# A change to a kernel

A Trainium2 kernel in raw Bass. Each change is traced through the code before it is run; then its result is given, and at the end why.

## The inputs

The reference program's inputs, by name, type and shape:

~~~text
x: float32 [6250, 128]
src: int32 [200000]
dst: int32 [200000]
L0_gnn_kernel: float32 [256, 128]
L0_gnn_bias: float32 [128]
L1_gnn_Wq: float32 [128, 128]
L1_gnn_bq: float32 [128]
L1_gnn_Wk: float32 [128, 128]
L1_gnn_bk: float32 [128]
L1_gnn_Wv: float32 [128, 128]
L1_gnn_bv: float32 [128]
L1_gnn_gamma: float32 [128]
L1_gnn_beta: float32 [128]
~~~

## The kernel

This version passes the check below. Parts that the changes do not touch are left out, as marked.

~~~python
from contextlib import ExitStack
import numpy as np
import concourse.bass as bass
from concourse import mybir
P = 128
FP32 = mybir.dt.float32
BF16 = mybir.dt.bfloat16
I32 = mybir.dt.int32
ALU = mybir.AluOpType
ACT = mybir.ActivationFunctionType
AX = mybir.AxisListType
N_NODES = 6250
N_EDGES = 200000
D = 128
HEADS = 8
HEAD_DIM = D // HEADS
W = D + HEADS
COLS = -(-N_EDGES // P)
SLOTS = COLS * P
FULL_TILES = N_EDGES // P
TAIL_EDGES = N_EDGES - FULL_TILES * P
NODE_TILES = -(-N_NODES // P)
NODE_SLOTS = NODE_TILES * P
LAST_NODES = N_NODES - (NODE_TILES - 1) * P
PAD_SRC = NODE_SLOTS - 1
LO = 64
LO_BITS = LO.bit_length() - 1
HI = NODE_SLOTS // LO
OFF_TABLE = 1 << 20
G = 4
GROUPS = -(-COLS // G)
GA = 12
STEPS_A = -(-COLS // GA)
ROW_GROUPS = 4
ROW_EDGES = ROW_GROUPS * G * P
SCATTER_SEMS = 4
J = 16
BLOCKS = -(-COLS // J)
RING0 = 4
RING1 = 3
NT = 4
NODE_STEPS = -(-NODE_TILES // NT)
CT = 512 // W
CROSS_STEPS = -(-NODE_TILES // CT)
class Count:
    def __init__(self, sem):
        self.sem, self.n = sem, 0
    def inc(self, ins, by=1):
        ins.then_inc(self.sem, by)
        self.n += by
        return self.n
def build(nc, x, src, dst, k0, b0, wq, bq, wk, bk, wv, bv, gamma, beta, out):
    def sb(name, shape, dt):
        return nc.sbuf_tensor(name, shape, dt).__enter__()
    def sbp(phase, name, shape, dt):
        return phase.enter_context(nc.sbuf_tensor(name, shape, dt))
    def sem(name):
        return nc.semaphore(name).__enter__()
    dram = lambda name, shape, dt: nc.dram_tensor(name, shape, dt, kind="Internal").ap()
# ... lines 60 to 66 left out
    bank = [nc.psum_tensor(f"bank{i}", [P, 512], FP32).__enter__() for i in range(8)]
    ident = sb("ident", [P, P], FP32)
# ... lines 69 to 71 left out
    earlier = sb("earlier", [P, G * P], BF16)
    before = sb("before", [HI, HI], FP32)
    ones = sb("ones", [P, P], FP32)
# ... lines 75 to 77 left out
    xs = sb("xs", [P, NODE_TILES, D], FP32)
    hs = sb("hs", [P, NODE_TILES, D], FP32)
    bnd = sb("bnd", [P, 2, NODE_TILES], FP32)
    deg = sb("deg", [P, NODE_TILES], FP32)
    has = sb("has", [P, NODE_TILES], FP32)
    rcnt = sb("rcnt", [P, NODE_TILES], FP32)
    tmpn = sb("tmpn", [P, NODE_TILES], FP32)
    end_i = sb("end_i", [P, NODE_TILES], I32)
    start_i = sb("start_i", [P, NODE_TILES], I32)
    lastn = sb("lastn", [P, NODE_TILES], FP32)
# ... lines 88 to 98 left out
    k0_s = sb("k0_s", [P, 2, D], FP32)
    wn = sb("wn", [P, 3, D], FP32)
    wT = sb("wT", [P, 3, D], FP32)
    brow = sb("brow", [1, 4, D], FP32)
    gam = sb("gam", [P, D], FP32)
    bet = sb("bet", [P, D], FP32)
    s_ld = sem("s_ld")
    s_clr = sem("s_clr")
    s_wl = sem("s_wl")
    s_wt = sem("s_wt")
    s_wTr = sem("s_wTr")
    def after(v, c, n=None):
        v.wait_ge(c.sem, c.n if n is None else n)
    with nc.Block() as block:
        c_pool = Count(sem("s_const"))
        @block.sync
        def _(sp):
            for i, w in enumerate((wq, wk, wv)):
                sp.dma_start(wn[:, i, :], w).then_inc(s_wl, 16)
            sp.dma_start(k0_s[:, :, :], k0.rearrange("(t p) f -> p t f", p=P)).then_inc(s_wl, 16)
            for i, b in enumerate((b0, bq, bk, bv)):
                sp.dma_start(brow[0:1, i, :], b.rearrange("(a n) -> a n", a=1)).then_inc(s_wl, 16)
            for t, b in ((gam, gamma), (bet, beta)):
                sp.dma_start(t[:, :], b.rearrange("(a n) -> a n", a=1).to_broadcast([P, D]))\
                  .then_inc(s_wl, 16)
            sp.wait_ge(s_wl, 16 * 10)
        @block.gpsimd
        def _(g):
            c_pool.inc(g.memset(ident[:, :], 0.0))
            c_pool.inc(g.memset(ones[:, :], 1.0))
            c_pool.inc(g.memset(earlier[:, :], 1.0))
            c_pool.inc(g.memset(before[:, :], 1.0))
            c_pool.inc(g.memset(nxt_i[:, :], -1))
            c_pool.inc(g.iota(iota_free[:, :], pattern=[[1, P]], base=0, channel_multiplier=0,
                              allow_small_or_imprecise_dtypes=True))
            c_pool.inc(g.iota(iota_hi[:, :, :], pattern=[[1, HI], [0, GA]], base=0, channel_multiplier=0,
                              allow_small_or_imprecise_dtypes=True))
            c_pool.inc(g.iota(tile_base[:, :], pattern=[[P, NODE_TILES]], base=0, channel_multiplier=0,
                              allow_small_or_imprecise_dtypes=True))
            after(g, c_pool)
            c_pool.inc(g.affine_select(out=ident[:, :], in_=ident[:, :], compare_op=ALU.not_equal,
                                       fill=1.0, base=0, pattern=[[-1, P]], channel_multiplier=1))
            e = earlier[:, (G - 1) * P:G * P]
            c_pool.inc(g.affine_select(out=e, in_=e, compare_op=ALU.is_gt, fill=0.0, base=0,
                                       pattern=[[-1, P]], channel_multiplier=1))
            c_pool.inc(g.affine_select(out=before[:, :], in_=before[:, :], compare_op=ALU.is_gt,
                                       fill=0.0, base=0, pattern=[[1, HI]], channel_multiplier=-1))
            after(g, c_pool)
            c_pool.inc(g.tensor_copy(identb[:, :], ident[:, :]))
            after(g, c_pool)
# ... lines 149 to 156 left out
    with ExitStack() as phase:
        pairs = sbp(phase, "pairs", [P, COLS, 2], I32)
        nat = sbp(phase, "nat", [P, 2, -(-COLS // P), P], I32)
        natf = sbp(phase, "natf", [P, 2, -(-COLS // P), P], FP32)
        src_f = sbp(phase, "src_f", [P, COLS], FP32)
        part_i = sbp(phase, "part_i", [P, COLS], I32)
        hi_b = sbp(phase, "hi_b", [P, COLS], BF16)
        lo_b = sbp(phase, "lo_b", [P, COLS], BF16)
        within = sbp(phase, "within", [P, COLS], FP32)
# ... lines 166 to 179 left out
        RC = -(-COLS // P)
        tail_rows = FULL_TILES - (RC - 1) * P
        s_nat = sem("s_nat")
        s_clear = sem("s_clear")
        s_natf = sem("s_natf")
        s_tr = sem("s_tr")
        s_trfree = sem("s_trfree")
        s_oha = sem("s_oha")
        s_ha = sem("s_ha")
        s_tot = sem("s_tot")
        s_ro = sem("s_ro")
# ... lines 191 to 211 left out
        with nc.Block() as block:
# ... lines 213 to 249 left out
            def _(v):
                c = Count(sem("s_v1"))
                v.memset(nat[:, 0, :, :], PAD_SRC).then_inc(s_clear, 1)
                v.memset(nat[:, 1, :, :], 0).then_inc(s_clear, 1)
                v.memset(xs[:, NODE_TILES - 1, :], 0.0).then_inc(s_clr, 1)
                v.wait_ge(s_nat, 16 * 6)
                v.wait_ge(s_clear, 2)
                for i in range(2):
                    v.tensor_copy(natf[:, i, :, :], nat[:, i, :, :]).then_inc(s_natf, 1)
                for k in range(2 * RC):
                    i, r = k % 2, k // 2
                    m = min(P, COLS - r * P)
                    v.wait_ge(s_tr, k + 1)
                    t = bank[k % 4][:, 0:m]
                    if i == 0:
                        c.inc(v.tensor_copy(src_f[:, r * P:r * P + m], t))
                    v.tensor_copy(pairs[:, r * P:r * P + m, i], t).then_inc(s_trfree, 1)
                v.wait_ge(s_trfree, 2 * RC)
                c.inc(v.tensor_scalar(out=part_i[:, :], in0=pairs[:, :, 0], scalar1=LO_BITS, scalar2=None,
                                      op0=ALU.arith_shift_right))
                after(v, c)
                c.inc(v.tensor_copy(hi_b[:, :], part_i[:, :]))
                after(v, c)
                c.inc(v.tensor_scalar(out=part_i[:, :], in0=pairs[:, :, 0], scalar1=LO - 1, scalar2=None,
                                      op0=ALU.bitwise_and))
                after(v, c)
                c.inc(v.tensor_copy(lo_b[:, :], part_i[:, :]))
                after(v, c)
                def one_hot(out, numbers, t0, m):
                    n = out.shape[1]
                    return v.tensor_tensor(out=out[:, :, 0:m], in0=iota_hi[:, 0:n, 0:m],
                                           in1=numbers[:, t0:t0 + m].unsqueeze(1).to_broadcast([P, n, m]),
                                           op=ALU.is_equal)
# ... lines 283 to 388 left out
            def _(t):
                for i in range(3):
                    ins = t.transpose(bank[7][:, i * P:(i + 1) * P], wn[:, i, :], ident[:, :])
                ins.then_inc(s_wt, 1)
                for k in range(2 * RC):
                    i, r = k % 2, k // 2
                    m = min(P, COLS - r * P)
                    t.wait_ge(s_natf, 2)
                    if k >= 4:
                        t.wait_ge(s_trfree, k - 3)
                    t.transpose(bank[k % 4][:, 0:m], natf[0:m, i, r, :], ident[0:m, 0:m]).then_inc(s_tr, 1)
                for k in range(STEPS_A):
                    m = min(GA, COLS - k * GA)
                    t.wait_ge(s_oha, 2 * k + 2)
                    for i in range(m):
                        ins = t.matmul(bank[6][0:HI, 0:LO], oh_hi_a[:, k % 2, :, i], oh_lo_a[:, k % 2, :, i],
                                       start=(k == 0 and i == 0), stop=(k * GA + i == COLS - 1))
                    ins.then_inc(s_ha, 1)
                t.wait_ge(s_wTr, 1)
                t.wait_ge(s_tot, 1)
                t.matmul(bank[7][0:HI, 0:1], before[:, :], scan[:, LO - 1:LO], start=True, stop=True)\
                 .then_inc(s_ro, 1)
                def count(g):
                    m = tiles_of(g)
                    t.wait_ge(s_oh, 2 * g + 2)
                    if g >= 2:
                        t.wait_ge(s_ht, g - 1)
                        t.wait_ge(s_tb, g - 1)
                    bb = bank[g % 2][:, :].bitcast(BF16)
                    for i in range(m):
                        ins = t.transpose(bb[0:HI, i * P:(i + 1) * P], oh_hi[:, g % 2, :, i], identb[:, :])
                    ins.then_inc(s_pt, 1)
                    for i in range(m):
                        ins = t.matmul(bank[2 + g % 2][0:HI, 0:LO], oh_hi[:, g % 2, :, i],
                                       oh_lo[:, g % 2, :, i], start=(i == 0), stop=(i == m - 1))
                    ins.then_inc(s_hg, 1)
                count(0)
                for g in range(GROUPS):
                    if g + 1 < GROUPS:
                        count(g + 1)
                    t.wait_ge(s_ht, g + 1)
                    t.wait_ge(s_tb, g)
                    if g >= 2:
                        t.wait_ge(s_pick, g - 1)
                    for i in range(tiles_of(g)):
                        ins = t.matmul(bank[4 + g % 2][:, i * LO:(i + 1) * LO],
                                       oh_hiT[:, g % 2, i * P:(i + 1) * P], table[:, g % 2, :],
                                       start=True, stop=True)
                    ins.then_inc(s_lk, 1)
            @block.scalar
            def _(a):
                a.wait_ge(s_wt, 1)
                a.activation(wT[:, :, :], bank[7][:, 0:3 * P].rearrange("p (a b) -> p a b", b=P), ACT.Copy)\
                 .then_inc(s_wTr, 1)
                for g in range(GROUPS):
                    n = tiles_of(g) * P
                    a.wait_ge(s_pt, g + 1)
                    if g >= 2:
                        a.wait_ge(s_lk, g - 1)
                    a.activation(oh_hiT[:, g % 2, 0:n], bank[g % 2][:, :].bitcast(BF16)[0:HI, 0:n],
                                 ACT.Copy).then_inc(s_ht, 1)
                    if g == 2 * NODE_TILES + 1:
                        a.wait_ge(s_var0, 1)
                        a.activation(rstd[:, :], rstd[:, :], ACT.Sqrt).then_inc(s_root0, 1)
            @block.gpsimd
            def _(g):
                for t in range(COLS):
                    if t % G == 0:
                        g.wait_ge(s_pos, t // G + 1)
                    g.indirect_dma_start(out=sorted_d, out_offset=bass.IndirectOffsetOnAxis(place[:, t:t + 1], 0),
                                         in_=pairs[:, t, :], in_offset=None)\
                     .then_inc(s_sc[t % SCATTER_SEMS], 16)
                for i in range(SCATTER_SEMS):
                    g.wait_ge(s_sc[i], 16 * len(range(i, COLS, SCATTER_SEMS)))
    mine = sb("mine", [P, NODE_TILES, P], FP32)
    s_so = sem("s_so")
    with nc.Block() as block:
        @block.sync
        def _(sp):
            view = sorted_d.rearrange("(p c) k -> p c k", c=COLS)
            with nc.allow_non_contiguous_dma("one element per partition, and bounds by node"):
                sp.dma_start(sed[:, :, :], view).then_inc(s_so, 16)
                sp.dma_start(nxt_i[0:P - 1, :], view[1:P, 0, 0:1]).then_inc(s_so, 16)
                for i in range(2):
                    sp.dma_start(bnd[:, i, :], bounds_d[i, :].rearrange("(n p) -> p n", p=P))\
                      .then_inc(s_so, 16)
        @block.vector
        def _(v):
            c = Count(sem("s_v2"))
            v.wait_ge(s_so, 64)
            c.inc(v.memset(same[:, 0:1], 0.0))
            c.inc(v.tensor_tensor(out=same[:, 1:], in0=sed[:, 1:, 0], in1=sed[:, 0:COLS - 1, 0],
                                  op=ALU.is_equal))
            c.inc(v.tensor_copy(last[:, :], sed[:, COLS - 1, 0:1]))
            c.inc(v.tensor_copy(nxt[:, :], nxt_i[:, :]))
            c.inc(v.tensor_tensor(out=deg[:, :], in0=bnd[:, 1, :], in1=bnd[:, 0, :], op=ALU.subtract))
            after(v, c)
            c.inc(v.tensor_copy(same_i[:, :], same[:, :]))
            c.inc(v.tensor_tensor(out=goes_on[:, :], in0=last[:, :], in1=nxt[:, :], op=ALU.is_equal))
            c.inc(v.tensor_scalar(out=lastn[:, :], in0=tile_base[:, :], scalar1=last[:, 0:1], scalar2=-1.0,
                                  op0=ALU.subtract, op1=ALU.mult))
            c.inc(v.tensor_scalar(out=has[:, :], in0=deg[:, :], scalar1=0.0, scalar2=None, op0=ALU.is_gt))
            c.inc(v.tensor_scalar(out=rcnt[:, :], in0=deg[:, :], scalar1=1.0, scalar2=None, op0=ALU.add))
            c.inc(v.tensor_scalar(out=end_i[:, :], in0=bnd[:, 1, :], scalar1=-1.0, scalar2=0.0,
                                  op0=ALU.add, op1=ALU.max))
            after(v, c)
            c.inc(v.tensor_scalar(out=tmpn[:, :], in0=deg[:, :], scalar1=0.0, scalar2=float(OFF_TABLE),
                                  op0=ALU.is_equal, op1=ALU.mult))
            c.inc(v.reciprocal(out=rcnt[:, :], in_=rcnt[:, :]))
            after(v, c)
            c.inc(v.tensor_tensor(out=start_i[:, :], in0=bnd[:, 0, :], in1=tmpn[:, :], op=ALU.add))
            after(v, c)
    width = lambda b: min(J, COLS - b * J)
    with ExitStack() as phase:
        rows0 = sbp(phase, "rows0", [P, RING0, J, D], FP32)
        s_g = [sem(f"s_g{i}") for i in range(RING0)]
        s_w = [sem(f"s_w{i}") for i in range(RING0)]
        s_run = sem("s_run")
        run_view = run0_d.rearrange("(p c) f -> p c f", c=COLS)
# ... lines 508 to 512 left out
        with nc.Block() as block:
            @block.gpsimd
            def _(g):
                for b in range(BLOCKS):
                    r = b % RING0
                    if b >= RING0:
                        g.wait_ge(s_w[r], 16 * (b // RING0))
                    for j in range(width(b)):
                        g.indirect_dma_start(out=rows0[:, r, j, :], out_offset=None, in_=h_d,
                                             in_offset=bass.IndirectOffsetOnAxis(sed[:, b * J + j, 1:2], 0))\
                         .then_inc(s_g[r], 16)
            @block.vector
            def _(v):
                c = Count(sem("s_v3"))
                for b in range(BLOCKS):
                    r = b % RING0
                    v.wait_ge(s_g[r], need[b])
                    for j in range(width(b)):
                        if b == 0 and j == 0:
                            continue
                        before_row = rows0[:, r, j - 1, :] if j else rows0[:, (b - 1) % RING0, J - 1, :]
                        after(v, c)
                        c.inc(v.scalar_tensor_tensor(out=rows0[:, r, j, :], in0=before_row,
                                                     scalar=same[:, b * J + j:b * J + j + 1],
                                                     in1=rows0[:, r, j, :], op0=ALU.mult, op1=ALU.add))
                    after(v, c)
                    if b < NODE_TILES:
                        c.inc(v.tensor_scalar(out=mine[:, b, :], in0=iota_free[:, :],
                                              scalar1=lastn[:, b:b + 1], scalar2=goes_on[:, 0:1],
                                              op0=ALU.is_equal, op1=ALU.mult))
                    if b == BLOCKS - 1:
                        c.inc(v.tensor_copy(tail0[:, :], rows0[:, r, width(b) - 1, :]))
                        after(v, c)
                    v.sem_inc(s_run, 1)
            @block.sync
            def _(sp):
                for b in range(BLOCKS):
                    r = b % RING0
                    sp.wait_ge(s_run, min(b + 2, BLOCKS))
                    sp.dma_start(run_view[:, b * J:b * J + width(b), :], rows0[:, r, 0:width(b), :])\
                      .then_inc(s_w[r], 16)
                for r in range(RING0):
                    sp.wait_ge(s_w[r], 16 * len(range(r, BLOCKS, RING0)))
    with ExitStack() as phase:
        sums = sbp(phase, "sums", [P, NODE_TILES, D], FP32)
        qs = sbp(phase, "qs", [P, NODE_TILES, D], FP32)
        redT = sbp(phase, "redT", [P, 2, NT * P], FP32)
        hT = sbp(phase, "hT", [P, 2, NT * P], FP32)
        h1T = sbp(phase, "h1T", [P, 2, NT * P], FP32)
        kv_s = sbp(phase, "kv_s", [P, 2, NT, 2 * D], FP32)
        s_e0 = [sem(f"s_e0{k}") for k in range(NODE_STEPS)]
        s_cr = sem("s_cr")
        s_red = sem("s_red")
        s_tt = sem("s_tt")
        s_ev = sem("s_ev")
# ... lines 568 to 574 left out
        s_q = sem("s_q")
        s_qc = sem("s_qc")
        s_kc = sem("s_kc")
        s_kw = [sem(f"s_kw{i}") for i in range(2)]
        s_qw = sem("s_qw")
        s_qsc = sem("s_qsc")
        lot = lambda k: range(k * NT, min((k + 1) * NT, NODE_TILES))
        cut = lambda k: slice(k * NT, min((k + 1) * NT, NODE_TILES))
        nt = lambda k: len(lot(k))
        tiles = lambda b, m: b[:, 0:m * P].rearrange("p (n f) -> p n f", f=D)
        crossb, redb, hb, prodb, h1b, qb = bank[0], bank[1], bank[2], bank[3], bank[4], bank[5]
        kvb = bank[6:8]
        with nc.Block() as block:
            @block.gpsimd
            def _(g):
                for k in range(NODE_STEPS):
                    for n in lot(k):
                        g.indirect_dma_start(out=sums[:, n, :], out_offset=None, in_=run0_d,
                                             in_offset=bass.IndirectOffsetOnAxis(end_i[:, n:n + 1], 0))\
                         .then_inc(s_e0[k], 16)
                for k in range(NODE_STEPS):
                    g.wait_ge(s_e0[k], 16 * nt(k))
                for k in range(NODE_STEPS):
                    g.wait_ge(s_qc, k + 1)
                    for n in lot(k):
                        g.indirect_dma_start(out=run0_d,
                                             out_offset=bass.IndirectOffsetOnAxis(start_i[:, n:n + 1], 0),
                                             in_=qs[:, n, :], in_offset=None, bounds_check=SLOTS - 1,
                                             oob_is_err=False).then_inc(s_qsc, 16)
                g.wait_ge(s_qw, 16)
                g.indirect_dma_start(out=q_first[:, :], out_offset=None, in_=q_d,
                                     in_offset=bass.IndirectOffsetOnAxis(sed[:, 0, 0:1], 0)).then_inc(s_qsc, 16)
                g.wait_ge(s_qsc, 16 * (NODE_TILES + 1))
            @block.vector
            def _(v):
                c = Count(sem("s_v4"))
                def mean(k):
                    v.wait_ge(s_e0[k], 16 * nt(k))
                    v.wait_ge(s_cr, k + 1)
                    for i, n in enumerate(lot(k)):
                        c.inc(v.scalar_tensor_tensor(out=sums[:, n, :], in0=sums[:, n, :],
                                                     scalar=has[:, n:n + 1], in1=crossb[:, i * P:(i + 1) * P],
                                                     op0=ALU.mult, op1=ALU.add))
                    after(v, c)
                    c.inc(v.scalar_tensor_tensor(out=sums[:, cut(k), :], in0=hs[:, cut(k), :], scalar=2.0,
                                                 in1=sums[:, cut(k), :], op0=ALU.mult, op1=ALU.add))
                    after(v, c)
                    for n in lot(k):
                        last_one = v.tensor_scalar(out=sums[:, n, :], in0=sums[:, n, :],
                                                   scalar1=rcnt[:, n:n + 1], scalar2=None, op0=ALU.mult)
                        last_one.then_inc(s_red, 1)
                def add_x(k):
                    v.wait_ge(s_mm, k + 1)
                    v.scalar_tensor_tensor(out=xs[:, cut(k), :], in0=tiles(prodb, nt(k)), scalar=0.0,
                                           in1=xs[:, cut(k), :], op0=ALU.max, op1=ALU.add).then_inc(s_x1, 1)
                    v.wait_ge(s_x1, k + 1)
                    statistics(v, c, xs, lot(k), lambda cut_k: v.tensor_scalar(
                        out=rstd[:, cut_k], in0=mv[:, cut_k, 1], scalar1=1e-5, scalar2=None,
                        op0=ALU.add).then_inc(s_var1, 1))
                def normed(k):
                    v.wait_ge(s_root1, k + 1)
                    c.inc(v.reciprocal(out=rstd[:, cut(k)], in_=rstd[:, cut(k)]))
                    after(v, c)
                    for n in lot(k):
                        c.inc(v.tensor_scalar(out=hs[:, n, :], in0=xs[:, n, :], scalar1=mv[:, n, 0:1],
                                              scalar2=rstd[:, n:n + 1], op0=ALU.subtract, op1=ALU.mult))
                    after(v, c)
                    v.tensor_scalar(out=hs[:, cut(k), :], in0=hs[:, cut(k), :], scalar1=0.0, scalar2=None,
                                    op0=ALU.max).then_inc(s_h1, 1)
                def keep_q(k):
                    v.wait_ge(s_q, k + 1)
                    v.tensor_copy(qs[:, cut(k), :], tiles(qb, nt(k))).then_inc(s_qc, 1)
                for k in range(NODE_STEPS + 4):
                    for lag, stage in ((4, keep_q), (2, normed), (1, add_x), (0, mean)):
                        if 0 <= k - lag < NODE_STEPS:
                            stage(k - lag)
            @block.tensor
            def _(t):
                def layer0(k):
                    if k:
                        t.wait_ge(s_red, k * NT)
                    for i, n in enumerate(lot(k)):
                        ins = t.matmul(crossb[:, i * P:(i + 1) * P], mine[:, n, :], tail0[:, :],
                                       start=True, stop=True)
                    ins.then_inc(s_cr, 1)
                    t.wait_ge(s_red, min((k + 1) * NT, NODE_TILES))
                    if k:
                        t.wait_ge(s_ev, 2 * k)
                    for b, rows in ((redb, sums), (hb, hs)):
                        for i, n in enumerate(lot(k)):
                            ins = t.transpose(b[:, i * P:(i + 1) * P], rows[:, n, :], ident[:, :])
                        ins.then_inc(s_tt, 1)
                    t.wait_ge(s_ev, 2 * k + 2)
                    if k:
                        t.wait_ge(s_x1, k)
                    for i in range(nt(k)):
                        o = prodb[:, i * P:(i + 1) * P]
                        t.matmul(o, redT[:, k % 2, i * P:(i + 1) * P], k0_s[:, 0, :], start=True, stop=False)
                        t.matmul(o, hT[:, k % 2, i * P:(i + 1) * P], k0_s[:, 1, :], start=False, stop=False)
                        ins = t.matmul(o, ones[0:1, :], brow[0:1, 0, :], start=False, stop=True)
                    ins.then_inc(s_mm, 1)
                def project(k):
                    t.wait_ge(s_h1, k + 1)
                    if k:
                        t.wait_ge(s_e1, k)
                    for i, n in enumerate(lot(k)):
                        ins = t.transpose(h1b[:, i * P:(i + 1) * P], hs[:, n, :], ident[:, :])
                    ins.then_inc(s_t1, 1)
                    t.wait_ge(s_e1, k + 1)
                    if k:
                        t.wait_ge(s_qc, k)
                        t.wait_ge(s_kc, 2 * k)
                    for i in range(nt(k)):
                        hx = h1T[:, k % 2, i * P:(i + 1) * P]
                        o = qb[:, i * P:(i + 1) * P]
                        t.matmul(o, hx, wT[:, 0, :], start=True, stop=False)
                        t.matmul(o, ones[0:1, :], brow[0:1, 1, :], start=False, stop=True)
                        o = kvb[i // 2][:, (i % 2) * 2 * D:(i % 2 + 1) * 2 * D]
                        t.matmul(o, hx, wT[:, 1:3, :].rearrange("p a b -> p (a b)"), start=True, stop=False)
                        ins = t.matmul(o, ones[0:1, :], brow[0:1, 2:4, :].rearrange("p a b -> p (a b)"),
                                       start=False, stop=True)
                    ins.then_inc(s_q, 1)
                for k in range(NODE_STEPS + 3):
                    if k < NODE_STEPS:
                        layer0(k)
                    if k >= 3:
                        project(k - 3)
            @block.scalar
            def _(a):
                def copy_means(k):
                    m = nt(k) * P
                    a.wait_ge(s_tt, 2 * k + 1)
                    if k >= 2:
                        a.wait_ge(s_mm, k - 1)
                    a.activation(redT[:, k % 2, 0:m], redb[:, 0:m], ACT.Copy).then_inc(s_ev, 1)
                    a.wait_ge(s_tt, 2 * k + 2)
                    a.activation(hT[:, k % 2, 0:m], hb[:, 0:m], ACT.Copy).then_inc(s_ev, 1)
                def take_root(k):
                    a.wait_ge(s_var1, k + 1)
                    a.activation(rstd[:, cut(k)], rstd[:, cut(k)], ACT.Sqrt).then_inc(s_root1, 1)
                def copy_projections(k):
                    m = nt(k)
                    a.wait_ge(s_t1, k + 1)
                    if k >= 2:
                        a.wait_ge(s_q, k - 1)
                    a.activation(h1T[:, k % 2, 0:m * P], h1b[:, 0:m * P], ACT.Copy).then_inc(s_e1, 1)
                    a.wait_ge(s_q, k + 1)
                    if k >= 2:
                        a.wait_ge(s_kw[k % 2], 16 * (k // 2))
                    for i in range(2):
                        mm = min(2, m - 2 * i)
                        if mm <= 0:
                            a.sem_inc(s_kc, 1)
                            continue
                        a.activation(kv_s[:, k % 2, 2 * i:2 * i + mm, :],
                                     kvb[i][:, 0:mm * 2 * D].rearrange("p (n f) -> p n f", f=2 * D),
                                     ACT.Copy).then_inc(s_kc, 1)
                for k in range(NODE_STEPS + 3):
                    for lag, stage in ((0, copy_means), (1, take_root), (3, copy_projections)):
                        if 0 <= k - lag < NODE_STEPS:
                            stage(k - lag)
            @block.sync
            def _(sp):
                kv_view = kv_d.rearrange("(n p) f -> p n f", p=P)
                for k in range(NODE_STEPS):
                    sp.wait_ge(s_kc, 2 * k + 2)
                    sp.dma_start(kv_view[:, cut(k), :], kv_s[:, k % 2, 0:nt(k), :])\
                      .then_inc(s_kw[k % 2], 16)
                sp.wait_ge(s_qc, NODE_STEPS)
                sp.dma_start(q_d.rearrange("(n p) f -> p n f", p=P), qs[:, :, :]).then_inc(s_qw, 16)
                for i in range(2):
                    sp.wait_ge(s_kw[i], 16 * len(range(i, NODE_STEPS, 2)))
                sp.wait_ge(s_qw, 16)
    with ExitStack() as phase:
        qrow = sbp(phase, "qrow", [P, RING1, J, D], FP32)
        kvrow = sbp(phase, "kvrow", [P, RING1, J, 2 * D], FP32)
        att = sbp(phase, "att", [P, 2, J, HEADS], FP32)
# ... lines 752 to 769 left out
            def _(g):
                for b in range(BLOCKS):
                    r = b % RING1
                    if b >= RING1:
                        g.wait_ge(s_kfree, b - RING1 + 1)
                    for j in range(width(b)):
                        g.indirect_dma_start(out=kvrow[:, r, j, :], out_offset=None, in_=kv_d,
                                             in_offset=bass.IndirectOffsetOnAxis(sed[:, b * J + j, 1:2], 0))\
                         .then_inc(s_gk[r], 16)
# ... lines 779 to 847 left out
            def _(a):
                for b in range(BLOCKS):
                    m = width(b)
                    a.wait_ge(s_att, b + 1)
                    if b >= 2:
                        a.wait_ge(s_w1[b % 2], 16 * (b // 2))
                        a.wait_ge(s_run1, b)
                    a.activation(wrow[:, b % 2, 0:m, D:W], att[:, b % 2, 0:m, :], ACT.Exp,
                                 scale=float(HEAD_DIM) ** -0.5).then_inc(s_exp, 1)
            @block.sync
            def _(sp):
                def load(b):
                    r = b % RING1
                    if b >= RING1:
                        sp.wait_ge(s_qfree, b - RING1 + 1)
                        sp.wait_ge(s_att, b - RING1 + 1)
                    sp.dma_start(qrow[:, r, 0:width(b), :], q_view[:, b * J:b * J + width(b), :])\
                      .then_inc(s_ql[r], 16)
                for b in range(RING1 - 1):
                    load(b)
                for b in range(BLOCKS):
                    if b + RING1 - 1 < BLOCKS:
                        load(b + RING1 - 1)
                    sp.wait_ge(s_run1, b + 1)
                    sp.dma_start(w_view[:, b * J:b * J + width(b), :], wrow[:, b % 2, 0:width(b), :])\
                      .then_inc(s_w1[b % 2], 16)
                for i in range(2):
                    sp.wait_ge(s_w1[i], 16 * len(range(i, BLOCKS, 2)))
# ... lines 876 to 890 left out
            def _(g):
                for k in range(CROSS_STEPS):
                    for n in lot1(k):
                        g.indirect_dma_start(out=sums1[:, n, :], out_offset=None, in_=run1_d,
                                             in_offset=bass.IndirectOffsetOnAxis(end_i[:, n:n + 1], 0))\
                         .then_inc(s_e[k], 16)
            @block.tensor
            def _(t):
                for k in range(CROSS_STEPS):
                    if k >= 8:
                        t.wait_ge(s_a1, k - 7)
                    for i, n in enumerate(lot1(k)):
                        ins = t.matmul(bank[k % 8][:, i * W:(i + 1) * W], mine[:, n, :], tail1[:, :],
                                       start=True, stop=True)
                    ins.then_inc(s_c1, 1)
            @block.scalar
            def _(a):
                for k in range(CROSS_STEPS):
                    a.wait_ge(s_var2, k + 1)
                    a.activation(rstd[:, cut1(k)], rstd[:, cut1(k)], ACT.Sqrt).then_inc(s_root2, 1)
# ... lines 911 to 956 left out
            def _(sp):
                body = out[0:(NODE_TILES - 1) * P, :].rearrange("(n p) f -> p n f", p=P)
                for k in range(CROSS_STEPS):
                    sp.wait_ge(s_fin, min((k + 1) * CT, NODE_TILES))
                    n0, n1 = k * CT, min((k + 1) * CT, NODE_TILES - 1)
                    if n1 > n0:
                        sp.dma_start(body[:, n0:n1, :], o1[:, n0:n1, :]).then_inc(s_out, 16)
                sp.dma_start(out[(NODE_TILES - 1) * P:N_NODES, :], o1[0:LAST_NODES, NODE_TILES - 1, :])\
                  .then_inc(s_out, 16)
                sp.wait_ge(s_out, 16 * (-(-(NODE_TILES - 1) // CT) + 1))
_INS = ['x', 'src', 'dst', 'L0_gnn_kernel', 'L0_gnn_bias', 'L1_gnn_Wq', 'L1_gnn_bq', 'L1_gnn_Wk',
        'L1_gnn_bk', 'L1_gnn_Wv', 'L1_gnn_bv', 'L1_gnn_gamma', 'L1_gnn_beta']
def kernel(**inputs):
# ... lines 970 to 973 left out
    for name in _INS:
        a = np.ascontiguousarray(inputs[name])
        arrays[f"in_{name}"] = a
        args.append(nc.dram_tensor(f"in_{name}", a.shape, mybir.dt.from_np(a.dtype), kind="ExternalInput").ap())
    out = nc.dram_tensor("out", (N_NODES, D), FP32, kind="ExternalOutput").ap()
# ... lines 979 to 982 left out
~~~

## The check

Each version is built for the chip and then run in the instruction-level simulator with its race detector on. The run must end, and the outputs must be finite and agree with the reference within bounds. A version can fail by a data race, a semaphore race, a deadlock, NaN or inf, wrong values, a read of memory that it has not written, or a refusal by the build. The simulator fills memory that was never written with NaN and refuses most reads of bytes that still belong to an earlier tile. The race detector takes semaphore waits and drains, with what follows from them, as order. Queue order serves between TensorE's matmuls and transposes, except in the row-tile case below; on another engine it does not order a compute instruction's write after an earlier compute instruction's read, whatever the distance. It also counts as data races, when nothing orders them, two engines on one PSUM bank and 32-partition quadrant, reads included; two matmuls from different row tiles of one tiling mode into one bank and quadrant; and two Pool instructions in which different Q7 cores both read or both write the same 16 partitions, the cores being counted from each operand's start partition. A wait on an engine's compute instruction covers its earlier compute instructions. Most reads of SBUF or PSUM bytes last written under another tensor's name are refused, padding included.

## Change 1, to the kernel above

~~~diff
--- before.py
+++ after.py
@@ -81,6 +81,7 @@
     deg = sb("deg", [P, NODE_TILES], FP32)
     has = sb("has", [P, NODE_TILES], FP32)
     rcnt = sb("rcnt", [P, NODE_TILES], FP32)
+    rcnt2 = sb("rcnt2", [P, NODE_TILES], FP32)
     tmpn = sb("tmpn", [P, NODE_TILES], FP32)
     end_i = sb("end_i", [P, NODE_TILES], I32)
     start_i = sb("start_i", [P, NODE_TILES], I32)
@@ -99,7 +100,7 @@
     k0_s = sb("k0_s", [P, 2, D], FP32)
     wn = sb("wn", [P, 3, D], FP32)
     wT = sb("wT", [P, 3, D], FP32)
-    brow = sb("brow", [1, 4, D], FP32)
+    bias = sb("bias", [P, 4, D], FP32)
     gam = sb("gam", [P, D], FP32)
     bet = sb("bet", [P, D], FP32)
     s_ld = sem("s_ld")
@@ -117,7 +118,8 @@
                 sp.dma_start(wn[:, i, :], w).then_inc(s_wl, 16)
             sp.dma_start(k0_s[:, :, :], k0.rearrange("(t p) f -> p t f", p=P)).then_inc(s_wl, 16)
             for i, b in enumerate((b0, bq, bk, bv)):
-                sp.dma_start(brow[0:1, i, :], b.rearrange("(a n) -> a n", a=1)).then_inc(s_wl, 16)
+                sp.dma_start(bias[:, i, :], b.rearrange("(a n) -> a n", a=1).to_broadcast([P, D]))\
+                  .then_inc(s_wl, 16)
             for t, b in ((gam, gamma), (bet, beta)):
                 sp.dma_start(t[:, :], b.rearrange("(a n) -> a n", a=1).to_broadcast([P, D]))\
                   .then_inc(s_wl, 16)
@@ -159,7 +161,8 @@
         nat = sbp(phase, "nat", [P, 2, -(-COLS // P), P], I32)
         natf = sbp(phase, "natf", [P, 2, -(-COLS // P), P], FP32)
         src_f = sbp(phase, "src_f", [P, COLS], FP32)
-        part_i = sbp(phase, "part_i", [P, COLS], I32)
+        lo_i = sbp(phase, "lo_i", [P, COLS], I32)
+        hi_i = sbp(phase, "hi_i", [P, COLS], I32)
         hi_b = sbp(phase, "hi_b", [P, COLS], BF16)
         lo_b = sbp(phase, "lo_b", [P, COLS], BF16)
         within = sbp(phase, "within", [P, COLS], FP32)
@@ -183,7 +186,7 @@
         s_clear = sem("s_clear")
         s_natf = sem("s_natf")
         s_tr = sem("s_tr")
-        s_trfree = sem("s_trfree")
+        s_pairs = sem("s_pairs")
         s_oha = sem("s_oha")
         s_ha = sem("s_ha")
         s_tot = sem("s_tot")
@@ -256,24 +259,15 @@
                 v.wait_ge(s_clear, 2)
                 for i in range(2):
                     v.tensor_copy(natf[:, i, :, :], nat[:, i, :, :]).then_inc(s_natf, 1)
-                for k in range(2 * RC):
-                    i, r = k % 2, k // 2
-                    m = min(P, COLS - r * P)
-                    v.wait_ge(s_tr, k + 1)
-                    t = bank[k % 4][:, 0:m]
-                    if i == 0:
-                        c.inc(v.tensor_copy(src_f[:, r * P:r * P + m], t))
-                    v.tensor_copy(pairs[:, r * P:r * P + m, i], t).then_inc(s_trfree, 1)
-                v.wait_ge(s_trfree, 2 * RC)
-                c.inc(v.tensor_scalar(out=part_i[:, :], in0=pairs[:, :, 0], scalar1=LO_BITS, scalar2=None,
+                v.wait_ge(s_pairs, RC)
+                c.inc(v.tensor_scalar(out=hi_i[:, :], in0=pairs[:, :, 0], scalar1=LO_BITS, scalar2=None,
                                       op0=ALU.arith_shift_right))
+                c.inc(v.tensor_scalar(out=lo_i[:, :], in0=pairs[:, :, 0], scalar1=LO - 1, scalar2=None,
+                                      op0=ALU.bitwise_and))
+                c.inc(v.tensor_copy(src_f[:, :], pairs[:, :, 0]))
                 after(v, c)
-                c.inc(v.tensor_copy(hi_b[:, :], part_i[:, :]))
-                after(v, c)
-                c.inc(v.tensor_scalar(out=part_i[:, :], in0=pairs[:, :, 0], scalar1=LO - 1, scalar2=None,
-                                      op0=ALU.bitwise_and))
-                after(v, c)
-                c.inc(v.tensor_copy(lo_b[:, :], part_i[:, :]))
+                c.inc(v.tensor_copy(hi_b[:, :], hi_i[:, :]))
+                c.inc(v.tensor_copy(lo_b[:, :], lo_i[:, :]))
                 after(v, c)
                 def one_hot(out, numbers, t0, m):
                     n = out.shape[1]
@@ -391,11 +385,11 @@
                     ins = t.transpose(bank[7][:, i * P:(i + 1) * P], wn[:, i, :], ident[:, :])
                 ins.then_inc(s_wt, 1)
                 for k in range(2 * RC):
-                    i, r = k % 2, k // 2
+                    i, r = k // RC, k % RC
                     m = min(P, COLS - r * P)
-                    t.wait_ge(s_natf, 2)
+                    t.wait_ge(s_natf, i + 1)
                     if k >= 4:
-                        t.wait_ge(s_trfree, k - 3)
+                        t.wait_ge(s_pairs, k - 3)
                     t.transpose(bank[k % 4][:, 0:m], natf[0:m, i, r, :], ident[0:m, 0:m]).then_inc(s_tr, 1)
                 for k in range(STEPS_A):
                     m = min(GA, COLS - k * GA)
@@ -422,6 +416,7 @@
                         ins = t.matmul(bank[2 + g % 2][0:HI, 0:LO], oh_hi[:, g % 2, :, i],
                                        oh_lo[:, g % 2, :, i], start=(i == 0), stop=(i == m - 1))
                     ins.then_inc(s_hg, 1)
+                t.wait_ge(s_pairs, 2 * RC)
                 count(0)
                 for g in range(GROUPS):
                     if g + 1 < GROUPS:
@@ -440,6 +435,12 @@
                 a.wait_ge(s_wt, 1)
                 a.activation(wT[:, :, :], bank[7][:, 0:3 * P].rearrange("p (a b) -> p a b", b=P), ACT.Copy)\
                  .then_inc(s_wTr, 1)
+                for k in range(2 * RC):
+                    i, r = k // RC, k % RC
+                    m = min(P, COLS - r * P)
+                    a.wait_ge(s_tr, k + 1)
+                    a.activation(pairs[:, r * P:r * P + m, i], bank[k % 4][:, 0:m], ACT.Copy)\
+                     .then_inc(s_pairs, 1)
                 for g in range(GROUPS):
                     n = tiles_of(g) * P
                     a.wait_ge(s_pt, g + 1)
@@ -453,6 +454,8 @@
             @block.gpsimd
             def _(g):
                 for t in range(COLS):
+                    if t == 0:
+                        g.wait_ge(s_pairs, 2 * RC)
                     if t % G == 0:
                         g.wait_ge(s_pos, t // G + 1)
                     g.indirect_dma_start(out=sorted_d, out_offset=bass.IndirectOffsetOnAxis(place[:, t:t + 1], 0),
@@ -461,6 +464,8 @@
                 for i in range(SCATTER_SEMS):
                     g.wait_ge(s_sc[i], 16 * len(range(i, COLS, SCATTER_SEMS)))
     mine = sb("mine", [P, NODE_TILES, P], FP32)
+    layer0 = ExitStack()
+    own = sbp(layer0, "own", [P, NODE_TILES, D], FP32)
     s_so = sem("s_so")
     with nc.Block() as block:
         @block.sync
@@ -496,11 +501,17 @@
                                   op0=ALU.is_equal, op1=ALU.mult))
             c.inc(v.reciprocal(out=rcnt[:, :], in_=rcnt[:, :]))
             after(v, c)
+            c.inc(v.tensor_scalar(out=rcnt2[:, :], in0=rcnt[:, :], scalar1=2.0, scalar2=None, op0=ALU.mult))
             c.inc(v.tensor_tensor(out=start_i[:, :], in0=bnd[:, 0, :], in1=tmpn[:, :], op=ALU.add))
             after(v, c)
     width = lambda b: min(J, COLS - b * J)
     with ExitStack() as phase:
         rows0 = sbp(phase, "rows0", [P, RING0, J, D], FP32)
+        h0T = sbp(phase, "h0T", [P, 2, P], FP32)
+        s_ht0 = sem("s_ht0")
+        s_hc0 = sem("s_hc0")
+        s_hk = sem("s_hk")
+        s_own = sem("s_own")
         s_g = [sem(f"s_g{i}") for i in range(RING0)]
         s_w = [sem(f"s_w{i}") for i in range(RING0)]
         s_run = sem("s_run")
@@ -540,10 +551,35 @@
                         c.inc(v.tensor_scalar(out=mine[:, b, :], in0=iota_free[:, :],
                                               scalar1=lastn[:, b:b + 1], scalar2=goes_on[:, 0:1],
                                               op0=ALU.is_equal, op1=ALU.mult))
+                        v.wait_ge(s_hk, b + 1)
+                        c.inc(v.tensor_tensor(out=own[:, b, :], in0=bank[2 + b % 2][:, D:2 * D],
+                                              in1=bias[:, 0, :], op=ALU.add))
+                        after(v, c)
+                        v.scalar_tensor_tensor(out=own[:, b, :], in0=bank[2 + b % 2][:, 0:D],
+                                               scalar=rcnt2[:, b:b + 1], in1=own[:, b, :],
+                                               op0=ALU.mult, op1=ALU.add).then_inc(s_own, 1)
                     if b == BLOCKS - 1:
                         c.inc(v.tensor_copy(tail0[:, :], rows0[:, r, width(b) - 1, :]))
                         after(v, c)
                     v.sem_inc(s_run, 1)
+            @block.tensor
+            def _(t):
+                for n in range(NODE_TILES):
+                    if n >= 2:
+                        t.wait_ge(s_hc0, n - 1)
+                        t.wait_ge(s_own, n - 1)
+                    t.transpose(bank[n % 2][:, 0:P], hs[:, n, :], ident[:, :]).then_inc(s_ht0, 1)
+                    t.wait_ge(s_hc0, n + 1)
+                    t.matmul(bank[2 + n % 2][:, 0:2 * D], h0T[:, n % 2, :],
+                             k0_s[:, :, :].rearrange("p a b -> p (a b)"), start=True, stop=True)\
+                     .then_inc(s_hk, 1)
+            @block.scalar
+            def _(a):
+                for n in range(NODE_TILES):
+                    a.wait_ge(s_ht0, n + 1)
+                    if n >= 2:
+                        a.wait_ge(s_hk, n - 1)
+                    a.activation(h0T[:, n % 2, :], bank[n % 2][:, 0:P], ACT.Copy).then_inc(s_hc0, 1)
             @block.sync
             def _(sp):
                 for b in range(BLOCKS):
@@ -556,8 +592,7 @@
     with ExitStack() as phase:
         sums = sbp(phase, "sums", [P, NODE_TILES, D], FP32)
         qs = sbp(phase, "qs", [P, NODE_TILES, D], FP32)
-        redT = sbp(phase, "redT", [P, 2, NT * P], FP32)
-        hT = sbp(phase, "hT", [P, 2, NT * P], FP32)
+        sumT = sbp(phase, "sumT", [P, 2, NT * P], FP32)
         h1T = sbp(phase, "h1T", [P, 2, NT * P], FP32)
         kv_s = sbp(phase, "kv_s", [P, 2, NT, 2 * D], FP32)
         s_e0 = [sem(f"s_e0{k}") for k in range(NODE_STEPS)]
@@ -582,7 +617,7 @@
         cut = lambda k: slice(k * NT, min((k + 1) * NT, NODE_TILES))
         nt = lambda k: len(lot(k))
         tiles = lambda b, m: b[:, 0:m * P].rearrange("p (n f) -> p n f", f=D)
-        crossb, redb, hb, prodb, h1b, qb = bank[0], bank[1], bank[2], bank[3], bank[4], bank[5]
+        crossb, sumb, prodb, h1b, qb = bank[0], bank[1], bank[3], bank[4], bank[5]
         kvb = bank[6:8]
         with nc.Block() as block:
             @block.gpsimd
@@ -608,24 +643,21 @@
             @block.vector
             def _(v):
                 c = Count(sem("s_v4"))
-                def mean(k):
+                def total(k):
                     v.wait_ge(s_e0[k], 16 * nt(k))
                     v.wait_ge(s_cr, k + 1)
                     for i, n in enumerate(lot(k)):
-                        c.inc(v.scalar_tensor_tensor(out=sums[:, n, :], in0=sums[:, n, :],
-                                                     scalar=has[:, n:n + 1], in1=crossb[:, i * P:(i + 1) * P],
-                                                     op0=ALU.mult, op1=ALU.add))
-                    after(v, c)
-                    c.inc(v.scalar_tensor_tensor(out=sums[:, cut(k), :], in0=hs[:, cut(k), :], scalar=2.0,
-                                                 in1=sums[:, cut(k), :], op0=ALU.mult, op1=ALU.add))
-                    after(v, c)
-                    for n in lot(k):
-                        last_one = v.tensor_scalar(out=sums[:, n, :], in0=sums[:, n, :],
-                                                   scalar1=rcnt[:, n:n + 1], scalar2=None, op0=ALU.mult)
-                        last_one.then_inc(s_red, 1)
+                        v.scalar_tensor_tensor(out=sums[:, n, :], in0=sums[:, n, :],
+                                               scalar=has[:, n:n + 1], in1=crossb[:, i * P:(i + 1) * P],
+                                               op0=ALU.mult, op1=ALU.add).then_inc(s_red, 1)
                 def add_x(k):
                     v.wait_ge(s_mm, k + 1)
-                    v.scalar_tensor_tensor(out=xs[:, cut(k), :], in0=tiles(prodb, nt(k)), scalar=0.0,
+                    for i, n in enumerate(lot(k)):
+                        c.inc(v.scalar_tensor_tensor(out=own[:, n, :], in0=prodb[:, i * P:(i + 1) * P],
+                                                     scalar=rcnt[:, n:n + 1], in1=own[:, n, :],
+                                                     op0=ALU.mult, op1=ALU.add))
+                    after(v, c)
+                    v.scalar_tensor_tensor(out=xs[:, cut(k), :], in0=own[:, cut(k), :], scalar=0.0,
                                            in1=xs[:, cut(k), :], op0=ALU.max, op1=ALU.add).then_inc(s_x1, 1)
                     v.wait_ge(s_x1, k + 1)
                     statistics(v, c, xs, lot(k), lambda cut_k: v.tensor_scalar(
@@ -641,11 +673,25 @@
                     after(v, c)
                     v.tensor_scalar(out=hs[:, cut(k), :], in0=hs[:, cut(k), :], scalar1=0.0, scalar2=None,
                                     op0=ALU.max).then_inc(s_h1, 1)
-                def keep_q(k):
+                def keep_projections(k):
                     v.wait_ge(s_q, k + 1)
-                    v.tensor_copy(qs[:, cut(k), :], tiles(qb, nt(k))).then_inc(s_qc, 1)
+                    if k >= 2:
+                        v.wait_ge(s_kw[k % 2], 16 * (k // 2))
+                    m = nt(k)
+                    wide = lambda b: b.to_broadcast([P, m, b.shape[2]])
+                    v.tensor_tensor(out=qs[:, cut(k), :], in0=tiles(qb, m), in1=wide(bias[:, 1:2, :]),
+                                    op=ALU.add).then_inc(s_qc, 1)
+                    for i in range(2):
+                        m = min(2, nt(k) - 2 * i)
+                        if m <= 0:
+                            v.sem_inc(s_kc, 1)
+                            continue
+                        v.tensor_tensor(out=kv_s[:, k % 2, 2 * i:2 * i + m, :],
+                                        in0=kvb[i][:, 0:m * 2 * D].rearrange("p (n f) -> p n f", f=2 * D),
+                                        in1=wide(bias[:, 2:4, :].rearrange("p a b -> p (a b)").unsqueeze(1)),
+                                        op=ALU.add).then_inc(s_kc, 1)
                 for k in range(NODE_STEPS + 4):
-                    for lag, stage in ((4, keep_q), (2, normed), (1, add_x), (0, mean)):
+                    for lag, stage in ((4, keep_projections), (2, normed), (1, add_x), (0, total)):
                         if 0 <= k - lag < NODE_STEPS:
                             stage(k - lag)
             @block.tensor
@@ -659,19 +705,16 @@
                     ins.then_inc(s_cr, 1)
                     t.wait_ge(s_red, min((k + 1) * NT, NODE_TILES))
                     if k:
-                        t.wait_ge(s_ev, 2 * k)
-                    for b, rows in ((redb, sums), (hb, hs)):
-                        for i, n in enumerate(lot(k)):
-                            ins = t.transpose(b[:, i * P:(i + 1) * P], rows[:, n, :], ident[:, :])
-                        ins.then_inc(s_tt, 1)
-                    t.wait_ge(s_ev, 2 * k + 2)
+                        t.wait_ge(s_ev, k)
+                    for i, n in enumerate(lot(k)):
+                        ins = t.transpose(sumb[:, i * P:(i + 1) * P], sums[:, n, :], ident[:, :])
+                    ins.then_inc(s_tt, 1)
+                    t.wait_ge(s_ev, k + 1)
                     if k:
                         t.wait_ge(s_x1, k)
                     for i in range(nt(k)):
-                        o = prodb[:, i * P:(i + 1) * P]
-                        t.matmul(o, redT[:, k % 2, i * P:(i + 1) * P], k0_s[:, 0, :], start=True, stop=False)
-                        t.matmul(o, hT[:, k % 2, i * P:(i + 1) * P], k0_s[:, 1, :], start=False, stop=False)
-                        ins = t.matmul(o, ones[0:1, :], brow[0:1, 0, :], start=False, stop=True)
+                        ins = t.matmul(prodb[:, i * P:(i + 1) * P], sumT[:, k % 2, i * P:(i + 1) * P],
+                                       k0_s[:, 0, :], start=True, stop=True)
                     ins.then_inc(s_mm, 1)
                 def project(k):
                     t.wait_ge(s_h1, k + 1)
@@ -687,12 +730,10 @@
                     for i in range(nt(k)):
                         hx = h1T[:, k % 2, i * P:(i + 1) * P]
                         o = qb[:, i * P:(i + 1) * P]
-                        t.matmul(o, hx, wT[:, 0, :], start=True, stop=False)
-                        t.matmul(o, ones[0:1, :], brow[0:1, 1, :], start=False, stop=True)
+                        t.matmul(o, hx, wT[:, 0, :], start=True, stop=True)
                         o = kvb[i // 2][:, (i % 2) * 2 * D:(i % 2 + 1) * 2 * D]
-                        t.matmul(o, hx, wT[:, 1:3, :].rearrange("p a b -> p (a b)"), start=True, stop=False)
-                        ins = t.matmul(o, ones[0:1, :], brow[0:1, 2:4, :].rearrange("p a b -> p (a b)"),
-                                       start=False, stop=True)
+                        ins = t.matmul(o, hx, wT[:, 1:3, :].rearrange("p a b -> p (a b)"),
+                                       start=True, stop=True)
                     ins.then_inc(s_q, 1)
                 for k in range(NODE_STEPS + 3):
                     if k < NODE_STEPS:
@@ -701,36 +742,23 @@
                         project(k - 3)
             @block.scalar
             def _(a):
-                def copy_means(k):
+                def copy_sums(k):
                     m = nt(k) * P
-                    a.wait_ge(s_tt, 2 * k + 1)
+                    a.wait_ge(s_tt, k + 1)
                     if k >= 2:
                         a.wait_ge(s_mm, k - 1)
-                    a.activation(redT[:, k % 2, 0:m], redb[:, 0:m], ACT.Copy).then_inc(s_ev, 1)
-                    a.wait_ge(s_tt, 2 * k + 2)
-                    a.activation(hT[:, k % 2, 0:m], hb[:, 0:m], ACT.Copy).then_inc(s_ev, 1)
+                    a.activation(sumT[:, k % 2, 0:m], sumb[:, 0:m], ACT.Copy).then_inc(s_ev, 1)
                 def take_root(k):
                     a.wait_ge(s_var1, k + 1)
                     a.activation(rstd[:, cut(k)], rstd[:, cut(k)], ACT.Sqrt).then_inc(s_root1, 1)
-                def copy_projections(k):
+                def copy_h(k):
                     m = nt(k)
                     a.wait_ge(s_t1, k + 1)
                     if k >= 2:
                         a.wait_ge(s_q, k - 1)
                     a.activation(h1T[:, k % 2, 0:m * P], h1b[:, 0:m * P], ACT.Copy).then_inc(s_e1, 1)
-                    a.wait_ge(s_q, k + 1)
-                    if k >= 2:
-                        a.wait_ge(s_kw[k % 2], 16 * (k // 2))
-                    for i in range(2):
-                        mm = min(2, m - 2 * i)
-                        if mm <= 0:
-                            a.sem_inc(s_kc, 1)
-                            continue
-                        a.activation(kv_s[:, k % 2, 2 * i:2 * i + mm, :],
-                                     kvb[i][:, 0:mm * 2 * D].rearrange("p (n f) -> p n f", f=2 * D),
-                                     ACT.Copy).then_inc(s_kc, 1)
                 for k in range(NODE_STEPS + 3):
-                    for lag, stage in ((0, copy_means), (1, take_root), (3, copy_projections)):
+                    for lag, stage in ((0, copy_sums), (1, take_root), (3, copy_h)):
                         if 0 <= k - lag < NODE_STEPS:
                             stage(k - lag)
             @block.sync
@@ -745,6 +773,7 @@
                 for i in range(2):
                     sp.wait_ge(s_kw[i], 16 * len(range(i, NODE_STEPS, 2)))
                 sp.wait_ge(s_qw, 16)
+    layer0.close()
     with ExitStack() as phase:
         qrow = sbp(phase, "qrow", [P, RING1, J, D], FP32)
         kvrow = sbp(phase, "kvrow", [P, RING1, J, 2 * D], FP32)
~~~

### Trace

1. The diff, hunk by hunk.
 - `rcnt2` [P,49] is added.
 - `brow` [1,4,D] becomes `bias` [P,4,D], loaded by broadcast DMAs on `s_wl`.
 - `part_i` splits into `lo_i` and `hi_i`; `s_trfree` becomes `s_pairs`.
 - Vector loses its PSUM evacuation loop, waits `s_pairs`, and fills `src_f` from `pairs`.
 - Tensor reorders the transposes to all of i=0, then all of i=1, on banks 0-3; it gains a wait before `count(0)`.
 - Scalar evacuates banks 0-3 into `pairs`; Pool waits `s_pairs` before scattering.
 - `own` [P,49,D] lives on an ExitStack `layer0`.
 - `rcnt2` is computed.
 - The run phase gains `h0T`, four semaphores, tensor and scalar blocks on banks 0-3, and vector work into `own`.
 - `redT`/`hT` become `sumT`; bank 2 is dropped.
 - `mean` becomes `total`; `add_x` works through `own`.
 - `keep_q` becomes `keep_projections`, taking `kv_s` and `s_kc` from Scalar.
 - `layer0` and `project` lose the bias matmuls; Scalar's stages shrink; `layer0.close()` is added.

2. Loads. The DMAs number 3+1+4+2 = 10, matching `sp.wait_ge(s_wl, 16 * 10)`. `bias` is filled on all 128 partitions in the form already used for `gam`. Bytes per partition are 4·128·4 = 2048, which the one-row `brow` also reserved on every partition.

3. Do the reordered transposes overrun a bank? COLS = 1563, RC = 13, so k is 0..25, with i=0 for k=0..12.
 - `t.wait_ge(s_natf, i + 1)`: the two natf copies increment in order, so value 1 means the source half is done and 2 the destination half.
 - At k=4, `t.wait_ge(s_pairs, 1)` means activation 0 has finished reading bank 0. At k=25 the wait is 22, which is activation 21 on bank 1 (25%4 = 21%4 = 1).
 - Last widths: r=12 gives m = 1563-1536 = 27, equal in both loops.
 Scalar's `a.wait_ge(s_tr, k + 1)` precedes each read. Banks are handed over properly.

4. Is `pairs` complete for each reader? Vector waits `s_pairs` 13, exactly column 0. It reads only `pairs[:, :, 0]` while Scalar may write `pairs[..., 1]`; those are alternate 4-byte words, so no byte is shared. Pool reads both columns, after `g.wait_ge(s_pairs, 2 * RC)`. Banks 0-3 are next written by `count`, after `t.wait_ge(s_pairs, 2 * RC)`. The fp32-to-int32 activation carries integers at or below 6271, which are exact. Three operations then `after`, two then `after`: `hi_i` and `lo_i` are separate buffers, so no write follows a read unordered. Users of `pairs` in the left-out helpers cannot be seen.

5. Can Scalar's new loop deadlock there? It needs `s_wt`, then `s_tr`; Tensor needs natf and `s_pairs`; Vector makes natf before waiting. The chain is acyclic, and the later g loop follows it.

6. `rcnt2` reads `rcnt` after the `after` that covers the reciprocal, and a final `after` ends the block. It is written well before its read.

7. Run phase, tensor against scalar.
 - n=0: transpose into bank 0, `s_ht0`=1; activation into `h0T[0]`, `s_hc0`=1; matmul into bank 2, 256 fp32 columns (1 KiB of the 2 KiB bank), `s_hk`=1.
 - n=1: banks 1 and 3.
 - n=2: waits `s_hc0` 1 and `s_own` 1, so bank 0 and bank 2 have been read. Activation 2 waits `s_hk` 1 before rewriting `h0T[0]`.
 - n=48: waits 47 and 47, covering tile 46 of equal parity.
 All hold.

8. Vector side of that phase. At b it waits `s_hk` b+1, reads `bank[2 + b % 2][:, D:2 * D]` into `own`, waits through `after`, then reads columns 0:D and rewrites `own` with `s_own`. Each operation has one PSUM tensor input; the PSUM page of the Trainium skill warns that a second PSUM input would read as zeros, which does not arise. The first read precedes the `s_own` increment through the `after`. BLOCKS = 98 exceeds 49, so every tile is made. The other waits of Vector (`s_g`) depend on Pool and Sync only, so no cycle forms. `hs` is not written in this block.

9. Arithmetic. The old value was `rcnt*(tot+2h)@K0 + h@K1 + b0`. The new `own` is `h@K1 + b0 + 2*rcnt*(h@K0)`; `add_x` adds `rcnt*(tot@K0)`. A row scale commutes with the product on the right. `k0_s` flattened gives K0 in columns 0:128 and K1 in 128:256, matching the reads.

10. `total` and `layer0`. Each tile's operation increments `s_red`; four at k=0, one at k=12 (tile 48), total 49, and the waits use min(...,49). `sumb` is rewritten after `s_ev` ≥ k; `sumT[k%2]` after `s_mm` k-1, the matmul of k-2. `prodb` at k waits `s_x1` k; `add_x(k-1)` reads it, runs `after`, and only then issues the operation that increments `s_x1`. Do writes to `hs` in `normed` meet an older reader? `total` and `layer0` no longer read `hs`; `project` reads after `s_h1`.

11. `keep_projections`. The closure `wide` sees the current `m`: nt(k) for `qs`, later 2 or 1 for kv, so shapes agree ([P,4,128], [P,2,256]). The slot wait at k=2 is 16·1, at k=12 it is 16·6, equal to the earlier DMAs on that parity. At k=12, m is 1 then -1, the latter taking `v.sem_inc(s_kc, 1)`; total 26, what Sync awaits. That bare increment cannot stand in for an earlier one: it follows `s_q` 13, and `project(12)` already waited `s_kc` 24. Both PSUM reads come after `s_q` k+1.

12. Order between engines. Vector trip k needs `project(k-4)`, from Tensor trip k-1; that needs `keep(k-5)` from Vector trip k-1 and `normed(k-4)` from trip k-2. `add_x(k-1)` needs `layer0(k-1)`, which needs `copy_sums(k-1)` and `total(k-1)`. Scalar's `copy_h(k-3)` needs `project(k-3)` transposes, after `normed(k-3)` in Vector trip k-1. The last trips are Tensor 15, Scalar 15, Vector 16. No cycle.

13. Lifetimes and space. `own` opens before the phases and closes after both, in stack order; the inner function `layer0` is local and does not hide the ExitStack at the close. The projection phase grows by 25088-4096 = 20992 bytes per partition. The total cannot be formed, but the passing attention phase prints 24576+49152+1024 bytes besides a 17408-byte `wrow` declared out of sight, against 91648 here, so the peak is comparable.

14. Weighing. No failure was followed to its end. The riskiest new access is Pool's and Vector's reading of `pairs` while Scalar fills it, closed by `g.wait_ge(s_pairs, 2 * RC)` and `v.wait_ge(s_pairs, RC)`. Remaining doubt lies in unseen lines and space. The forecast is a pass.

Verdict before the run: it passes the check (chance of passing: 88 in 100).

### Result

The version passed the check.

## Why change 1 passed

A near version failed with a data race:

~~~text
PsumBankConflict: PSUM bank conflict (core 0): Activation READ(bank0) and the earlier DVE READ(bank0) both use PSUM bank 0, partitions 0-31, and nothing orders them: the earlier instruction is DVE instruction #6 and engine Activation is only synchronized with DVE instructions through #4.
Prior Instruction I-319 : DVE TensorCopy wait:S[s_tr]>=1 out=[dt.float32@src_f_set:[[1563, 128], [1, 128]]] in=[dt.float32@bank0_set:[[512, 128], [1, 128]]]  update:S[s_v1]++1
Current Instruction I-17524 : ACT Activation wait:S[s_tr]>=1 out=[dt.int32@pairs_set:[[3126, 128], [2, 128]]] in=[dt.float32@bank0_set:[[512, 128], [1, 128]], 0, 1, 0] func=ActivationFunctionType.Copy  update:S[s_pairs]++1
~~~

From that version to this one (the hunks that bear on the fault; 4 others are left out):

~~~diff
--- before.py
+++ after.py
@@ -261,20 +260,13 @@
                 for i in range(2):
                     v.tensor_copy(natf[:, i, :, :], nat[:, i, :, :]).then_inc(s_natf, 1)
-                for r in range(RC):
-                    m = min(P, COLS - r * P)
-                    v.wait_ge(s_tr, r + 1)
-                    c.inc(v.tensor_copy(src_f[:, r * P:r * P + m], bank[r % 4][:, 0:m]))
-                    after(v, c)
-                    v.sem_inc(s_trfree, 1)
-                c.inc(v.tensor_copy(src_i[:, :], src_f[:, :]))
+                v.wait_ge(s_pairs, RC)
+                c.inc(v.tensor_scalar(out=hi_i[:, :], in0=pairs[:, :, 0], scalar1=LO_BITS, scalar2=None,
+                                      op0=ALU.arith_shift_right))
+                c.inc(v.tensor_scalar(out=lo_i[:, :], in0=pairs[:, :, 0], scalar1=LO - 1, scalar2=None,
+                                      op0=ALU.bitwise_and))
+                c.inc(v.tensor_copy(src_f[:, :], pairs[:, :, 0]))
                 after(v, c)
-                c.inc(v.tensor_scalar(out=hi_i[:, :], in0=src_i[:, :], scalar1=LO_BITS, scalar2=None,
-                                      op0=ALU.arith_shift_right))
-                after(v, c)
-                c.inc(v.tensor_scalar(out=src_i[:, :], in0=src_i[:, :], scalar1=LO - 1, scalar2=None,
-                                      op0=ALU.bitwise_and))
                 c.inc(v.tensor_copy(hi_b[:, :], hi_i[:, :]))
-                after(v, c)
-                c.inc(v.tensor_copy(lo_b[:, :], src_i[:, :]))
+                c.inc(v.tensor_copy(lo_b[:, :], lo_i[:, :]))
                 after(v, c)
                 def one_hot(out, numbers, t0, m):
~~~

The riskiest place is the evacuation of the transposes in banks 0-3, which the change moves from Vector to Scalar. In the kernel before the change, Vector made every read of these transposes itself (two reads of each source transpose, one of each destination transpose), so no second engine was involved.

The near version let both engines read. After `s_tr` reached 1, Vector ran `c.inc(v.tensor_copy(src_f[:, r * P:r * P + m], bank[r % 4][:, 0:m]))` (I-319) while Scalar copied the same bank 0 into `pairs` (I-17524). The message names this pair: two reads on one bank, partitions 0-31, with Activation ordered behind DVE only through #4 while the read is #6. The count likely fits the three memsets and then the two `natf` copies, with the transpose waiting on the first copy.

The rule comes from the message and the stated check. The Trainium skill's PSUM page agrees: ScalarE read against VectorE read on one bank and quadrant raised the collision on every measured execute.

In the passing version the Vector loop is gone. `v.wait_ge(s_pairs, RC)` holds Vector until 13 Scalar copies are done, and `c.inc(v.tensor_copy(src_f[:, :], pairs[:, :, 0]))` reads SBUF. Scalar is then the only reader of those banks, and the transposes are paced by `t.wait_ge(s_pairs, k - 3)`.

On a chip. No chip run of this version is shown, and a pass in the simulator leaves that open.

The trace in hindsight. The forecast was right. Step 4 decided it, with step 3: Vector reads `pairs` only behind `s_pairs` 13, and Scalar alone empties the banks. Neither step says that two readers of one bank would conflict, the fault the near version met.

Step 8 is false in "depend on Pool and Sync only": Sync's store waits on `s_run`, which Vector raises. At b=4, Pool needs `s_w[0]` at 16, and block 0's store needs `s_run` 2, given after Vector's block 1, so there is still no cycle.

Step 13 took the shape of `wrow` from its uses, and its total was left open; the pass settles that the space suffices. It also settles, for the simulator, step 4's alternate-word access to `pairs`.

To carry over. When a change moves part of a PSUM evacuation to another engine, check that no second engine still reads the same bank and quadrant after the same wait, since two reads count as a conflict too.
